# A change to a kernel

A Trainium2 kernel in raw Bass. Each change is traced through the code before it is run; then its result is given, and at the end why.

## The inputs

From the reference program:

~~~python
kernel_name = 'mk_macaron_d1_jaxref_r8_57b42b'
~~~

The reference program's inputs, by name, type and shape:

~~~text
L0_attn_x: float32 [32, 256, 128]
L0_attn_W_qk: float32 [128, 256]
L0_attn_b_qk: float32 [256]
L0_attn_W_v: float32 [128, 256]
L0_attn_b_v: float32 [256]
L0_attn_W_g: float32 [128, 256]
L0_attn_b_g: float32 [256]
L0_attn_W_o: float32 [256, 128]
L0_attn_b_o: float32 [128]
L0_ffn_Wfc_s: float32 [128, 512]
L0_ffn_bfc_s: float32 [512]
L0_ffn_Wproj_s: float32 [512, 128]
L0_ffn_bproj_s: float32 [128]
L0_ffn_Wr: float32 [128, 8]
L0_ffn_Wfc: float32 [8, 128, 512]
L0_ffn_bfc: float32 [8, 512]
L0_ffn_Wproj: float32 [8, 512, 128]
L0_ffn_bproj: float32 [8, 128]
~~~

## The kernel

This version passes the check below. Parts that the changes do not touch are left out, as marked.

~~~python
from contextlib import ExitStack
import numpy as np
import concourse.bass as bass
from concourse import mybir
F32 = mybir.dt.float32
F32R = mybir.dt.float32r
U32 = mybir.dt.uint32
ALU = mybir.AluOpType
ACT = mybir.ActivationFunctionType
AX = mybir.AxisListType
ds = bass.ds
P = 128
SEQ = 256
HEADS, KD, VD = 16, 8, 16
VB = HEADS * VD
HID = 512
NE = 8
EX = NE + 1
TOK = 512
SUB = TOK // P
CH = HID // P
LN_EPS = 1e-5
RMS_EPS = float(np.finfo(np.float32).eps)
DENOM_LO, DENOM_HI = 1.0, 50000.0
H_RING, HL_RING, UP_RING, Y_RING, T_RING = 3, 6, 3, 3, 2
CAUSAL = 3 * P
C_ID, C_IOTA, C_QLOW, C_KLOW, C_END = 0, P, P + NE, P + NE + 1, P + NE + 2
def ffn_phase(nc, m, name, load, store):
    tiles = m["tokens"] // TOK
    ctx = ExitStack()
    with ctx:
        def sb(n, shape, dt=F32):
            return ctx.enter_context(nc.sbuf_tensor(f"{name}_{n}", shape, dt))
        def pb(n):
            return ctx.enter_context(nc.psum_tensor(f"{name}_{n}", [P, 512], F32))
        def sem(n):
            return ctx.enter_context(nc.semaphore(f"{name}_{n}"))
        x, w_hi, w_lo, const = m["x"], m["w_hi"], m["w_lo"], m["const"]
        wr, b_up, b_down = sb("wr", [P, NE]), sb("b_up", [P, EX * CH]), sb("b_down", [EX, P])
        ident = const[:, C_ID:C_ID + P]
# ... lines 41 to 73 left out
        t_ps = pb("t")
        r_ps = pb("r")
# ... lines 76 to 83 left out
        acc_turned, x_updated = sem("acc_turned"), sem("x_updated")
# ... lines 85 to 89 left out
        STATS = 2 * SUB
        ROUTER = 7 + 2 * SUB
        block = ctx.enter_context(nc.Block())
        def first(t):
            return isinstance(t, int) and t == 0
# ... lines 95 to 291 left out
            def prep_stats(t):
                if load:
                    if isinstance(t, int) and t < 2:
                        dve.wait_ge((loaded_x0, loaded_x1)[t], 16)
                    else:
                        dve.wait_ge(loaded_x, 16)
                if not first(t):
                    dve.wait_ge(rstd_done, t)
                    dve.wait_ge(xn_done, SUB * t)
                for j in range(SUB):
                    dve.bn_stats(stats[:, j, :], x[:, ds(SUB * t + j, 1), :].squeeze(1)).then_inc(stats_step, 1)
                dve.wait_ge(stats_step, STATS * t + SUB)
                dve.memset(carrier[:], 0.0)
                for j in range(SUB):
                    dve.bn_aggr(mv[:, j, :], stats[:, j, :]).then_inc(stats_step, 1)
            def prep_normalise(t):
                dve.wait_ge(rstd_done, t + 1)
                dve.wait_ge(stats_step, STATS * (t + 1))
                if not first(t):
                    dve.wait_ge(xn_turned, t)
                for j in range(SUB):
                    dve.tensor_scalar(xn[:, j, :], x[:, ds(SUB * t + j, 1), :].squeeze(1), mv[:, j, 0:1],
                                      rstd[:, j:j + 1], ALU.subtract, ALU.mult).then_inc(xn_done, 1)
# ... lines 315 to 377 left out
            def update(t):
                dve.wait_ge(acc_turned, t + 1)
                rows = x[:, ds(SUB * t, SUB), :].rearrange("p j c -> p (j c)")
                dve.scalar_tensor_tensor(rows, t_ps[:], 0.5, rows, ALU.mult, ALU.add).then_inc(x_updated, 1)
# ... lines 382 to 428 left out
        def _(pool):
            def prep_rstd(t):
                pool.wait_ge(stats_step, STATS * (t + 1))
                if not first(t):
                    pool.wait_ge(xn_done, SUB * t)
                pool.tensor_tensor(veps[:], mv[:, :, 1], eps[:], ALU.add).then_inc(var_eps, 1)
                pool.wait_ge(var_eps, t + 1)
                pool.tensor_tensor(rstd[:], veps[:], half_neg[:], ALU.pow).then_inc(rstd_done, 1)
            def router_exp(t):
                pool.wait_ge(router_step, ROUTER * t + 2 + 2 * SUB)
                pool.tensor_tensor(egap[:], euler[:], gap[:], ALU.pow).then_inc(egap_done, 1)
            def add(t, e):
                pool.wait_ge(y_taken, EX * t + e + 1)
                if not first(t) or e > 1:
                    pool.wait_ge(acc_added, NE * t + e - 1)
                pool.tensor_tensor(acc[:], acc[:], gated[e % T_RING][:], ALU.add).then_inc(acc_added, 1)
            def tile(t, prep=True):
                for e in range(EX):
                    if e >= 2:
                        add(t, e - 1)
                    elif e == 0 and not first(t):
                        add(t - 1, EX - 1)
                    if prep:
                        if e == 1:
                            prep_rstd(t + 1)
                        if e == 4:
                            router_exp(t + 1)
            pool.wait_ge(preset, 1)
            prep_rstd(0)
            router_exp(0)
            tile(0)
            with pool.Fori(1, tiles - 1) as t:
                tile(t)
            tile(tiles - 1, prep=False)
            add(tiles - 1, EX - 1)
PAIRS = HEADS // 2
QT = 4
S_RING, M_RING, A_RING, F_RING = 2, 2, 2, 2
def retention_phase(nc, m):
    seqs = m["tokens"] // SEQ
    TB = SEQ // P
    ctx = ExitStack()
    with ctx:
        def sb(n, shape, dt=F32):
            return ctx.enter_context(nc.sbuf_tensor(f"ret_{n}", shape, dt))
        def pb(n, shape):
            return ctx.enter_context(nc.psum_tensor(f"ret_{n}", shape, F32))
        def sem(n):
            return ctx.enter_context(nc.semaphore(f"ret_{n}"))
        x, const = m["x"], m["const"]
        ident = const[:, C_ID:C_ID + P]
        mask = sb("mask", [P, HEADS, CAUSAL])
        wqk_hi = sb("wqk_hi", [P, 2 * QT * P], F32R)
        wqk_lo = sb("wqk_lo", [P, 2 * QT * P], F32R)
        wvg_hi = sb("wvg_hi", [P, 2 * VB], F32R)
        wvg_lo = sb("wvg_lo", [P, 2 * VB], F32R)
        wo = sb("wo", [P, VB // P, P])
        bqk = sb("bqk", [P, 2 * QT])
        bvg = sb("bvg", [P, 2 * VB])
        bo = sb("bo", [P, P])
        f = sb("f", [P, F_RING, 2, SEQ])
        qk = [sb(f"qk{i}", [P, 2 * QT, SEQ], F32R) for i in range(2)]
        vg = [sb(f"vg{i}", [P, TB, 2 * VB]) for i in range(2)]
        masked = [sb(f"masked{i}", [P, 2, CAUSAL]) for i in range(M_RING)]
        absed = [sb(f"absed{i}", [P, 2, CAUSAL]) for i in range(A_RING)]
        abs_hi = [sb(f"abs_hi{i}", [P, 2, CAUSAL], F32R) for i in range(A_RING)]
# ... lines 495 to 505 left out
        carrier = sb("carrier", [P, 1])
        half_neg = sb("half_neg", [P, TB * HEADS])
        ones = sb("ones", [P, 1])
        r_sb = [sb(f"r_sb{i}", [P, TB * VB]) for i in range(2)]
        square = sb("square", [P, TB * VB])
        denom = sb("denom", [P, TB * HEADS])
        ssum = sb("ssum", [P, TB * HEADS])
        gated_t = square
        s_ps = pb("s", [P, S_RING, 2, 512])
        r_ps = pb("r", [P, TB * VB])
        a_ps = pb("a", [P, 512])
        t_ps = pb("t", [P, 512])
        p_ps = pb("p", [P, 2, SEQ])
        loaded, loaded_mask = sem("loaded"), sem("loaded_mask")
        split_hi, split_lo, preset = sem("split_hi"), sem("split_lo"), sem("preset")
        stats_step, var_eps, rstd_done, xn_done = sem("stats_step"), sem("var_eps"), sem("rstd_done"), sem("xn_done")
        bias_added = sem("bias_added")
        xn_turned, x_hi_done, x_lo_done = sem("xn_turned"), sem("x_hi_done"), sem("x_lo_done")
        projected, f_done, qk_hi, qk_done, vg_done = sem("projected"), sem("f_done"), sem("qk_hi"), sem("qk_done"), sem("vg_done")
        scored, mask_done, mixed = sem("scored"), sem("mask_done"), sem("mixed")
        abs_done, abs_hi_done, abs_lo_done, summed = sem("abs_done"), sem("abs_hi_done"), sem("abs_lo_done"), sem("summed")
        sums_taken, sums_turned = sem("sums_taken"), sem("sums_turned")
        r_taken, square_done = sem("r_taken"), sem("square_done")
        norm_step, rms_done, r_gated, norm_applied = sem("norm_step"), sem("rms_done"), sem("r_gated"), sem("norm_applied")
        gated_turned, gated_t_done, out_done, x_updated = sem("gated_turned"), sem("gated_t_done"), sem("out_done"), sem("x_updated")
        STATS, NORM = 2 * TB, 4
        VG_ITEMS = TB
        ITEMS = QT + VG_ITEMS
        block = ctx.enter_context(nc.Block())
        def first(b):
            return isinstance(b, int) and b == 0
        @block.sync
        def _(sp):
            for dst, src in ((f[:].rearrange("p r k s -> p (r k s)"), m["w_qk_dram"]),
                             (vg[0][:, 0, :], m["w_vg_dram"]), (wo[:], m["w_o_dram"]), (bqk[:], m["b_qk_dram"]),
                             (bvg[:], m["b_vg_dram"].partition_broadcast(P)),
                             (bo[:], m["b_o_dram"].partition_broadcast(P))):
                sp.dma_start(dst, src).then_inc(loaded, 16)
            sp.dma_start(mask[:], m["mask_dram"]).then_inc(loaded_mask, 16)
        @block.tensor
        def _(pe):
            def turn(b):
                pe.wait_ge(xn_done, TB * (b + 1))
                if not isinstance(b, int) or b > 3:
                    pe.wait_ge(x_updated, b - 3)
                for j in range(TB):
                    last = pe.transpose(t_ps[:, j * P:(j + 1) * P], xn[:, j, :], ident)
                last.then_inc(xn_turned, 1)
            def project_qk(b, g):
                if g == 0:
                    pe.wait_ge(x_lo_done, b + 1)
                if not first(b) or g:
                    wait_bank(b, g)
                for k in range(2):
# ... lines 560 to 562 left out
                    last = pe.matmul(p_ps[:, k, :], wqk_lo[:, cols], x_hi[:], start=False, stop=True)
                last.then_inc(projected, 1)
            def project_vg(b, j):
                wait_bank(b, QT + j)
                out = p_ps[:].rearrange("p a b -> p (a b)")
                hi, lo = x_hi[:, j * P:(j + 1) * P], x_lo[:, j * P:(j + 1) * P]
                pe.matmul(out, hi, wvg_hi[:], start=True, stop=False)
                pe.matmul(out, hi, wvg_lo[:], start=False, stop=False)
                pe.matmul(out, lo, wvg_hi[:], start=False, stop=True).then_inc(projected, 1)
# ... lines 572 to 578 left out
            def scores(b, par, p):
                pe.wait_ge(qk_done, QT * b + p // 2 + 1)
                if not first(b) or p >= S_RING:
                    pe.wait_ge(mask_done, PAIRS * b + p - S_RING + 1)
                for i in range(2):
                    g, j = (2 * p + i) // 4, (2 * p + i) % 4
# ... lines 585 to 587 left out
                    last = pe.matmul(s_ps[:, p % S_RING, i, SEQ:2 * SEQ], k[:, 0:P], q, start=True, stop=True)
                last.then_inc(scored, 1)
            def mix(b, par, p):
                pe.wait_ge(mask_done, PAIRS * b + p + 1)
                if p == 0:
                    pe.wait_ge(vg_done, VG_ITEMS * (b + 1))
                    if not first(b):
                        pe.wait_ge(square_done, b)
                for i in range(2):
                    h = 2 * p + i
                    v0, v1 = (vg[par][:, j, h * VD:(h + 1) * VD] for j in range(TB))
                    o0, o1 = (r_ps[:, j * VB + h * VD:j * VB + (h + 1) * VD] for j in range(TB))
                    src = masked[p % M_RING]
                    pe.matmul(o0, src[:, i, P:2 * P], v0, start=True, stop=True)
                    pe.matmul(o1, src[:, i, 2 * P:3 * P], v0, start=True, stop=False)
                    last = pe.matmul(o1, src[:, i, 0:P], v1, start=False, stop=True)
                last.then_inc(mixed, 1)
            def add_up(b, p):
                pe.wait_ge(abs_lo_done, PAIRS * b + p + 1)
                if p == 0 and not first(b):
                    pe.wait_ge(sums_taken, b)
                for i in range(2):
                    h = 2 * p + i
                    one = pick[:, HEADS - 1 - h:HEADS - 1 - h + P]
                    out = a_ps[:, 0:CAUSAL]
                    pe.matmul(out, one, abs_hi[p % A_RING][:, i, :], start=(h == 0), stop=False)
                    last = pe.matmul(out, one, abs_lo[p % A_RING][:, i, :], start=False, stop=(h == HEADS - 1))
                last.then_inc(summed, 1)
            def turn_sums(b):
                pe.wait_ge(sums_taken, b + 1)
                if isinstance(b, int) and b >= seqs - 2:
                    pe.wait_ge(x_updated, b - 1)
                else:
                    pe.wait_ge(x_lo_done, b + 3)
                one = ident[0:HEADS, 0:HEADS]
                pe.matmul(t_ps[:, 0:HEADS], sums[:, P:2 * P], one, start=True, stop=True)
                pe.matmul(t_ps[:, HEADS:2 * HEADS], sums[:, 2 * P:3 * P], one, start=True, stop=False)
                pe.matmul(t_ps[:, HEADS:2 * HEADS], sums[:, 0:P], one, start=False, stop=True).then_inc(sums_turned, 1)
            def turn_gated(b, par):
                pe.wait_ge(norm_applied, b + 1)
                if isinstance(b, int) and b == seqs - 1:
                    pe.wait_ge(x_updated, b)
                else:
                    pe.wait_ge(norm_step, NORM * (b + 1) + 1)
                for j in range(TB):
                    for k in range(VB // P):
                        last = pe.transpose(t_ps[:, k * SEQ + j * P:k * SEQ + (j + 1) * P],
                                            r_sb[par][:, j * VB + k * P:j * VB + (k + 1) * P], ident)
                last.then_inc(gated_turned, 1)
            def project_out(b):
                pe.wait_ge(gated_t_done, b + 1)
                for j in range(TB):
                    for k in range(VB // P):
                        last = pe.matmul(t_ps[:, j * P:(j + 1) * P], gated_t[:, k * SEQ + j * P:k * SEQ + (j + 1) * P],
                                         wo[:, k, :], start=(k == 0), stop=(k == VB // P - 1))
                last.then_inc(out_done, 1)
            def sequence(b, par, prep=True):
                for p in range(PAIRS):
                    scores(b, par, p)
                    if p:
                        mix(b, par, p - 1)
                    elif not first(b):
                        mix(b - 1, 1 - par, PAIRS - 1)
                    if p >= 2:
                        add_up(b, p - 2)
                    elif not first(b):
                        add_up(b - 1, PAIRS - 2 + p)
                    if prep:
                        if p == 0:
                            turn(b + 1)
                        elif p <= QT:
                            project_qk(b + 1, p - 1)
                        elif p <= ITEMS:
                            project_vg(b + 1, p - QT - 1)
                    if not first(b):
                        if p == 2:
                            turn_sums(b - 1)
                    if not isinstance(b, int) or b > 1:
                        if p == 4:
                            turn_gated(b - 2, par)
                        if p == 5:
                            project_out(b - 2)
            pe.wait_ge(preset, 3)
            pe.wait_ge(split_lo, 2)
            turn(0)
            for g in range(QT):
# ... lines 674 to 683 left out
            mix(seqs - 1, 1, PAIRS - 1)
            add_up(seqs - 1, PAIRS - 2)
            add_up(seqs - 1, PAIRS - 1)
            turn_sums(seqs - 1)
            turn_gated(seqs - 2, 0)
            project_out(seqs - 2)
            turn_gated(seqs - 1, 1)
            project_out(seqs - 1)
        @block.scalar
        def _(act):
            def take_x(b):
                act.wait_ge(xn_turned, b + 1)
                if not first(b):
                    act.wait_ge(projected, ITEMS * b)
                act.activation(x_hi[:], t_ps[:, 0:SEQ], ACT.Copy).then_inc(x_hi_done, 1)
            def take_qk(b, g):
                act.wait_ge(projected, ITEMS * b + g + 1)
                if not first(b) or g >= F_RING:
                    act.wait_ge(qk_done, QT * b + g - F_RING + 1)
                for k in range(2):
                    act.activation(f[:, g % F_RING, k, :], p_ps[:, k, :], ACT.Identity,
                                   bias=bqk[:, 2 * g + k:2 * g + k + 1]).then_inc(f_done, 1)
            def magnitudes(b, p):
                act.wait_ge(mask_done, PAIRS * b + p + 1)
                if not first(b) or p >= A_RING:
                    act.wait_ge(abs_lo_done, PAIRS * b + p - A_RING + 1)
                act.activation(absed[p % A_RING][:], masked[p % M_RING][:], ACT.Abs).then_inc(abs_done, 1)
                act.wait_ge(abs_done, PAIRS * b + p + 1)
                if not first(b) or p >= A_RING:
                    act.wait_ge(summed, PAIRS * b + p - A_RING + 1)
                act.activation(abs_hi[p % A_RING][:], absed[p % A_RING][:], ACT.Copy).then_inc(abs_hi_done, 1)
            def take_r(b, par):
                act.wait_ge(mixed, PAIRS * (b + 1))
                if not isinstance(b, int) or b > 1:
                    act.wait_ge(gated_turned, b - 1)
                act.activation(r_sb[par][:], r_ps[:], ACT.Copy).then_inc(r_taken, 1)
                if not isinstance(b, int) or b > 1:
                    act.wait_ge(out_done, b - 1)
                act.activation(square[:], r_ps[:], ACT.Square).then_inc(square_done, 1)
            def take_sums(b):
                act.wait_ge(summed, PAIRS * (b + 1))
                if not first(b):
                    act.wait_ge(sums_turned, b)
                act.activation(sums[:], a_ps[0:HEADS, 0:CAUSAL], ACT.Copy).then_inc(sums_taken, 1)
            def take_gated(b):
                act.wait_ge(gated_turned, b + 1)
                act.wait_ge(norm_step, NORM * (b + 1) + 3 if not isinstance(b, int) or b < seqs - 1
                            else NORM * (b + 1))
                act.activation(gated_t[:], t_ps[:], ACT.Copy).then_inc(gated_t_done, 1)
            def sequence(b, par, prep=True):
                for p in range(PAIRS):
                    if p == 2 and not first(b):
                        take_sums(b - 1)
                    magnitudes(b, p)
                    if p == 0 and not first(b):
                        take_r(b - 1, 1 - par)
                    if prep:
                        if p == 0:
                            take_x(b + 1)
                        elif p <= QT:
                            take_qk(b + 1, p - 1)
                    if p == 5 and (not isinstance(b, int) or b > 1):
                        take_gated(b - 2)
            act.wait_ge(loaded, 96)
            act.activation(wqk_hi[:], f[:].rearrange("p r k s -> p (r k s)"), ACT.Copy).then_inc(split_hi, 1)
            act.activation(wvg_hi[:], vg[0][:, 0, :], ACT.Copy).then_inc(split_hi, 1)
            take_x(0)
            act.wait_ge(split_lo, 2)
            for g in range(QT):
                take_qk(0, g)
            sequence(0, 0)
            sequence(1, 1)
            with act.Fori(1, seqs // 2 - 1) as two:
                sequence(2 * two, 0)
                sequence(2 * two + 1, 1)
            sequence(seqs - 2, 0)
            sequence(seqs - 1, 1, prep=False)
            take_r(seqs - 1, 1)
            take_sums(seqs - 1)
            take_gated(seqs - 2)
            take_gated(seqs - 1)
        @block.vector
        def _(dve):
            def prep_stats(b):
                if not first(b):
                    dve.wait_ge(rstd_done, b)
                    dve.wait_ge(xn_done, TB * b)
                for j in range(TB):
                    dve.bn_stats(stats[:, j, :], x[:, ds(TB * b + j, 1), :].squeeze(1)).then_inc(stats_step, 1)
                dve.wait_ge(stats_step, STATS * b + TB)
                dve.memset(carrier[:], 0.0)
                for j in range(TB):
                    dve.bn_aggr(mv[:, j, :], stats[:, j, :]).then_inc(stats_step, 1)
            def prep_normalise(b):
# ... lines 778 to 781 left out
                for j in range(TB):
                    dve.tensor_scalar(xn[:, j, :], x[:, ds(TB * b + j, 1), :].squeeze(1), mv[:, j, 0:1],
                                      rstd[:, j:j + 1], ALU.subtract, ALU.mult).then_inc(xn_done, 1)
            def split_x(b):
                dve.wait_ge(x_hi_done, b + 1)
                dve.tensor_tensor(x_lo[:], t_ps[:, 0:SEQ], x_hi[:].bitcast(F32), ALU.subtract).then_inc(x_lo_done, 1)
            def split_qk(b, par, g):
                dve.wait_ge(qk_hi, QT * b + g + 1)
                for k in range(2):
                    part = qk[par][:, 2 * g + k, :]
                    low = const[:, C_QLOW + k:C_QLOW + k + 1]
                    last = dve.scalar_tensor_tensor(part, part.bitcast(F32), low, f[:, g % F_RING, k, :], ALU.mult, ALU.add)
                last.then_inc(qk_done, 1)
            def take_vg(b, par, j):
                dve.wait_ge(projected, ITEMS * b + QT + j + 1)
                if not first(b) and not (isinstance(b, int) and b < 2):
                    dve.wait_ge(mixed, PAIRS * (b - 1))
                    dve.wait_ge(r_gated, b - 1)
                dve.tensor_tensor(vg[par][:, j, :], p_ps[:].rearrange("p a b -> p (a b)"), bvg[:], ALU.add)\
                   .then_inc(vg_done, 1)
            def apply_mask(b, p):
                dve.wait_ge(scored, PAIRS * b + p + 1)
                if not first(b) or p >= M_RING:
                    dve.wait_ge(mixed, PAIRS * b + p - M_RING + 1)
                    dve.wait_ge(abs_done, PAIRS * b + p - M_RING + 1)
                dve.tensor_tensor(masked[p % M_RING][:], s_ps[:, p % S_RING, :, P:4 * P], mask[:, 2 * p:2 * p + 2, :],
                                  ALU.mult).then_inc(mask_done, 1)
            def abs_low(b, p):
                dve.wait_ge(abs_hi_done, PAIRS * b + p + 1)
                if not first(b) or p >= A_RING:
                    dve.wait_ge(summed, PAIRS * b + p - A_RING + 1)
                dve.tensor_tensor(abs_lo[p % A_RING][:], absed[p % A_RING][:], abs_hi[p % A_RING][:].bitcast(F32),
                                  ALU.subtract).then_inc(abs_lo_done, 1)
            def norm_denominator(b):
                base = NORM * b
                dve.wait_ge(sums_turned, b + 1)
                if not first(b):
                    dve.wait_ge(norm_step, base)
                dve.tensor_scalar(denom[:], t_ps[:, 0:TB * HEADS], DENOM_LO, DENOM_HI, ALU.max, ALU.min).then_inc(norm_step, 1)
                dve.wait_ge(norm_step, base + 1)
                dve.scalar_tensor_tensor(denom[:], denom[:], RMS_EPS, denom[:], ALU.mult, ALU.mult).then_inc(norm_step, 1)
                dve.wait_ge(square_done, b + 1)
                if not first(b):
                    dve.wait_ge(norm_applied, b)
                dve.tensor_reduce(ssum[:], square[:].rearrange("p (h d) -> p h d", d=VD), AX.X, ALU.add).then_inc(norm_step, 1)
                dve.wait_ge(norm_step, base + 3)
                dve.scalar_tensor_tensor(ssum[:], ssum[:], 1.0 / VD, denom[:], ALU.mult, ALU.add).then_inc(norm_step, 1)
            def norm_apply(b, par):
                wide = r_sb[par][:].rearrange("p (h d) -> p h d", d=VD)
                dve.wait_ge(r_gated, b + 1)
                dve.wait_ge(rms_done, b + 1)
                dve.tensor_tensor(wide, wide, ssum[:].unsqueeze(2).to_broadcast([P, TB * HEADS, VD]), ALU.mult)\
                   .then_inc(norm_applied, 1)
            def update(b):
                dve.wait_ge(out_done, b + 1)
                dve.wait_ge(bias_added, b + 1)
                rows = x[:, ds(TB * b, TB), :].rearrange("p j c -> p (j c)")
                dve.tensor_tensor(rows, t_ps[:, 0:SEQ], rows, ALU.add).then_inc(x_updated, 1)
            def sequence(b, par, prep=True):
                for p in range(PAIRS):
                    apply_mask(b, p)
                    if p:
                        abs_low(b, p - 1)
                    elif not first(b):
                        abs_low(b - 1, PAIRS - 1)
                    if prep:
                        if p == 0:
                            split_x(b + 1)
                        elif 2 <= p <= QT + 1:
                            split_qk(b + 1, 1 - par, p - 2)
                        if p == 5 or p == 6:
                            take_vg(b + 1, 1 - par, p - 5)
                        if p == 6 and not is_second_last(b):
                            prep_stats(b + 2)
                        if p == 7 and not is_second_last(b):
                            prep_normalise(b + 2)
                    if not first(b):
                        if p == 3:
                            norm_denominator(b - 1)
                        if p == 7:
                            norm_apply(b - 1, 1 - par)
                    if p == 5 and (not isinstance(b, int) or b > 1):
                        update(b - 2)
            def is_second_last(b):
                return isinstance(b, int) and b == seqs - 2
            dve.memset(half_neg[:], -0.5)
            dve.memset(eps[:], LN_EPS).then_inc(preset, 1)
            dve.memset(pick[:].bitcast(F32), 0.0).then_inc(preset, 1)
            dve.wait_ge(preset, 2)
            dve.memset(pick[:, HEADS - 1:HEADS].bitcast(F32), 1.0)
            dve.memset(ones[:], 1.0).then_inc(preset, 1)
            prep_stats(0)
            prep_normalise(0)
            for k, (lo, src, hi) in enumerate(((wqk_lo, f[:].rearrange("p r k s -> p (r k s)"), wqk_hi),
                                               (wvg_lo, vg[0][:, 0, :], wvg_hi))):
                dve.wait_ge(split_hi, k + 1)
                dve.tensor_tensor(lo[:], src, hi[:].bitcast(F32), ALU.subtract).then_inc(split_lo, 1)
            dve.wait_ge(split_lo, 2)
            split_x(0)
            for g in range(QT):
# ... lines 882 to 892 left out
            sequence(seqs - 2, 0)
            sequence(seqs - 1, 1, prep=False)
            abs_low(seqs - 1, PAIRS - 1)
            norm_denominator(seqs - 1)
            update(seqs - 2)
            norm_apply(seqs - 1, 1)
            update(seqs - 1)
        @block.gpsimd
        def _(pool):
            def prep_rstd(b):
                pool.wait_ge(stats_step, STATS * (b + 1))
                if not first(b):
                    pool.wait_ge(xn_done, TB * b)
                pool.tensor_tensor(veps[:], mv[:, :, 1], eps[:], ALU.add).then_inc(var_eps, 1)
                pool.wait_ge(var_eps, b + 1)
                pool.tensor_tensor(rstd[:], veps[:], half_neg[:, 0:TB], ALU.pow).then_inc(rstd_done, 1)
            def add_bias(b):
                pool.wait_ge(xn_done, TB * (b + 1))
                rows = x[:, ds(TB * b, TB), :]
                pool.tensor_tensor(rows, rows, bo[:].unsqueeze(1).to_broadcast([P, TB, P]), ALU.add).then_inc(bias_added, 1)
            def qk_high(b, par, g):
                pool.wait_ge(f_done, 2 * (QT * b + g + 1))
                if not isinstance(b, int) or b > 1:
                    pool.wait_ge(scored, PAIRS * (b - 1))
                wide = [P, 2, SEQ]
                pool.tensor_tensor(qk[par][:, 2 * g:2 * g + 2, :], f[:, g % F_RING, :, :],
                                   ones[:].unsqueeze(2).to_broadcast(wide), ALU.mult).then_inc(qk_hi, 1)
            def apply_gates(b, par):
                pool.wait_ge(r_taken, b + 1)
                flat = r_sb[par][:].rearrange("p (j c) -> p j c", j=TB)
                pool.tensor_tensor(flat, flat, vg[par][:, :, VB:2 * VB], ALU.mult).then_inc(r_gated, 1)
            def rms_scale(b):
                pool.wait_ge(norm_step, NORM * b + 4)
                if not first(b):
                    pool.wait_ge(norm_applied, b)
                pool.tensor_tensor(ssum[:], ssum[:], half_neg[:], ALU.pow).then_inc(rms_done, 1)
            def sequence(b, par, prep=True):
                if not first(b):
                    apply_gates(b - 1, 1 - par)
                if prep:
                    for g in range(QT):
                        qk_high(b + 1, 1 - par, g)
                if not first(b):
                    rms_scale(b - 1)
                if prep:
                    if not (isinstance(b, int) and b == seqs - 2):
                        prep_rstd(b + 2)
                        add_bias(b + 2)
            pool.wait_ge(preset, 3)
            prep_rstd(0)
            pool.wait_ge(loaded, 96)
            add_bias(0)
            for g in range(QT):
                qk_high(0, 0, g)
            prep_rstd(1)
            add_bias(1)
            sequence(0, 0)
            sequence(1, 1)
            with pool.Fori(1, seqs // 2 - 1) as two:
                sequence(2 * two, 0)
                sequence(2 * two + 1, 1)
            sequence(seqs - 2, 0)
            sequence(seqs - 1, 1, prep=False)
            apply_gates(seqs - 1, 1)
            rms_scale(seqs - 1)
def build(nc, x, const, mask, w_qk, b_qk, w_vg, b_vg, w_o, b_o, wfc_s, wproj_s, wr, wfc, wproj, b_up, b_down,
# ... lines 959 to 961 left out
    with ctx:
        def sb(n, shape, dt=F32):
            return ctx.enter_context(nc.sbuf_tensor(n, shape, dt))
# ... lines 965 to 998 left out
def kernel(L0_attn_x, L0_attn_W_qk, L0_attn_b_qk, L0_attn_W_v, L0_attn_b_v, L0_attn_W_g, L0_attn_b_g,
# ... lines 1000 to 1026 left out
    for name, a in arrays.items():
        a = np.ascontiguousarray(a)
        feeds[f"in_{name}"] = a
        args.append(nc.dram_tensor(f"in_{name}", a.shape, mybir.dt.from_np(a.dtype), kind="ExternalInput").ap())
    args.append(nc.dram_tensor("gate_scratch", (NE, TOK), F32).ap())
    args.append(nc.dram_tensor("out", feeds["in_x"].shape, F32, kind="ExternalOutput").ap())
# ... lines 1033 to 1036 left out
~~~

## The check

Each version is built for the chip and then run in the instruction-level simulator with its race detector on. The run must end, and the outputs must be finite and agree with the reference within bounds. A version can fail by a data race, a semaphore race, a deadlock, NaN or inf, wrong values, a read of memory that it has not written, or a refusal by the build. The simulator fills memory that was never written with NaN and refuses most reads of bytes that still belong to an earlier tile.

## Change 1, to the kernel above

~~~diff
--- before.py
+++ after.py
@@ -463,7 +463,7 @@
             add(tiles - 1, EX - 1)
 PAIRS = HEADS // 2
 QT = 4
-S_RING, M_RING, A_RING, F_RING = 2, 2, 2, 2
+S_RING, M_RING, A_RING = 2, 2, 2
 def retention_phase(nc, m):
     seqs = m["tokens"] // SEQ
     TB = SEQ // P
@@ -486,9 +486,10 @@
         bqk = sb("bqk", [P, 2 * QT])
         bvg = sb("bvg", [P, 2 * VB])
         bo = sb("bo", [P, P])
-        f = sb("f", [P, F_RING, 2, SEQ])
+        f = sb("f", [P, 2, SEQ])
         qk = [sb(f"qk{i}", [P, 2 * QT, SEQ], F32R) for i in range(2)]
-        vg = [sb(f"vg{i}", [P, TB, 2 * VB]) for i in range(2)]
+        v = [sb(f"v{i}", [P, TB, PAIRS, 3, VD]) for i in range(2)]
+        gates = [sb(f"gates{i}", [P, TB, VB]) for i in range(2)]
         masked = [sb(f"masked{i}", [P, 2, CAUSAL]) for i in range(M_RING)]
         absed = [sb(f"absed{i}", [P, 2, CAUSAL]) for i in range(A_RING)]
         abs_hi = [sb(f"abs_hi{i}", [P, 2, CAUSAL], F32R) for i in range(A_RING)]
@@ -506,11 +507,14 @@
         carrier = sb("carrier", [P, 1])
         half_neg = sb("half_neg", [P, TB * HEADS])
         ones = sb("ones", [P, 1])
-        r_sb = [sb(f"r_sb{i}", [P, TB * VB]) for i in range(2)]
+        r_turned = sb("r_turned", [P, TB * VB])
+        r_sb = sb("r_sb", [P, TB * VB])
         square = sb("square", [P, TB * VB])
         denom = sb("denom", [P, TB * HEADS])
         ssum = sb("ssum", [P, TB * HEADS])
         gated_t = square
+        w_qk = mask[:].rearrange("p h c -> p (h c)")[:, 0:2 * QT * P]
+        w_vg = mask[:].rearrange("p h c -> p (h c)")[:, 2 * QT * P:2 * QT * P + 2 * VB]
         s_ps = pb("s", [P, S_RING, 2, 512])
         r_ps = pb("r", [P, TB * VB])
         a_ps = pb("a", [P, 512])
@@ -521,11 +525,11 @@
         stats_step, var_eps, rstd_done, xn_done = sem("stats_step"), sem("var_eps"), sem("rstd_done"), sem("xn_done")
         bias_added = sem("bias_added")
         xn_turned, x_hi_done, x_lo_done = sem("xn_turned"), sem("x_hi_done"), sem("x_lo_done")
-        projected, f_done, qk_hi, qk_done, vg_done = sem("projected"), sem("f_done"), sem("qk_hi"), sem("qk_done"), sem("vg_done")
+        projected, f_done, qk_done, vg_done = sem("projected"), sem("f_done"), sem("qk_done"), sem("vg_done")
         scored, mask_done, mixed = sem("scored"), sem("mask_done"), sem("mixed")
         abs_done, abs_hi_done, abs_lo_done, summed = sem("abs_done"), sem("abs_hi_done"), sem("abs_lo_done"), sem("summed")
         sums_taken, sums_turned = sem("sums_taken"), sem("sums_turned")
-        r_taken, square_done = sem("r_taken"), sem("square_done")
+        r_evicted, r_back, r_taken, square_done = sem("r_evicted"), sem("r_back"), sem("r_taken"), sem("square_done")
         norm_step, rms_done, r_gated, norm_applied = sem("norm_step"), sem("rms_done"), sem("r_gated"), sem("norm_applied")
         gated_turned, gated_t_done, out_done, x_updated = sem("gated_turned"), sem("gated_t_done"), sem("out_done"), sem("x_updated")
         STATS, NORM = 2 * TB, 4
@@ -536,18 +540,18 @@
             return isinstance(b, int) and b == 0
         @block.sync
         def _(sp):
-            for dst, src in ((f[:].rearrange("p r k s -> p (r k s)"), m["w_qk_dram"]),
-                             (vg[0][:, 0, :], m["w_vg_dram"]), (wo[:], m["w_o_dram"]), (bqk[:], m["b_qk_dram"]),
+            for dst, src in ((w_qk, m["w_qk_dram"]), (w_vg, m["w_vg_dram"]), (wo[:], m["w_o_dram"]), (bqk[:], m["b_qk_dram"]),
                              (bvg[:], m["b_vg_dram"].partition_broadcast(P)),
                              (bo[:], m["b_o_dram"].partition_broadcast(P))):
                 sp.dma_start(dst, src).then_inc(loaded, 16)
+            sp.wait_ge(split_lo, 2)
             sp.dma_start(mask[:], m["mask_dram"]).then_inc(loaded_mask, 16)
         @block.tensor
         def _(pe):
             def turn(b):
                 pe.wait_ge(xn_done, TB * (b + 1))
-                if not isinstance(b, int) or b > 3:
-                    pe.wait_ge(x_updated, b - 3)
+                if not isinstance(b, int) or b > 2:
+                    pe.wait_ge(square_done, b - 2)
                 for j in range(TB):
                     last = pe.transpose(t_ps[:, j * P:(j + 1) * P], xn[:, j, :], ident)
                 last.then_inc(xn_turned, 1)
@@ -592,15 +596,13 @@
                 if p == 0:
                     pe.wait_ge(vg_done, VG_ITEMS * (b + 1))
                     if not first(b):
-                        pe.wait_ge(square_done, b)
+                        pe.wait_ge(r_evicted, b)
+                rows, base = slice(32 * (p % 4), 32 * (p % 4) + 32), p // 4 * SEQ
                 for i in range(2):
-                    h = 2 * p + i
-                    v0, v1 = (vg[par][:, j, h * VD:(h + 1) * VD] for j in range(TB))
-                    o0, o1 = (r_ps[:, j * VB + h * VD:j * VB + (h + 1) * VD] for j in range(TB))
+                    v0, v1 = (v[par][:, j, p, i:i + 2, :].rearrange("p a d -> p (a d)") for j in range(TB))
                     src = masked[p % M_RING]
-                    pe.matmul(o0, src[:, i, P:2 * P], v0, start=True, stop=True)
-                    pe.matmul(o1, src[:, i, 2 * P:3 * P], v0, start=True, stop=False)
-                    last = pe.matmul(o1, src[:, i, 0:P], v1, start=False, stop=True)
+                    pe.matmul(r_ps[rows, base:base + SEQ], v0, src[:, i, P:3 * P], start=(i == 0), stop=False)
+                    last = pe.matmul(r_ps[rows, base + P:base + SEQ], v1, src[:, i, 0:P], start=False, stop=(i == 1))
                 last.then_inc(mixed, 1)
             def add_up(b, p):
                 pe.wait_ge(abs_lo_done, PAIRS * b + p + 1)
@@ -615,24 +617,32 @@
                 last.then_inc(summed, 1)
             def turn_sums(b):
                 pe.wait_ge(sums_taken, b + 1)
-                if isinstance(b, int) and b >= seqs - 2:
-                    pe.wait_ge(x_updated, b - 1)
+                if first(b):
+                    pe.wait_ge(x_lo_done, 3)
                 else:
-                    pe.wait_ge(x_lo_done, b + 3)
+                    pe.wait_ge(x_updated, b)
                 one = ident[0:HEADS, 0:HEADS]
                 pe.matmul(t_ps[:, 0:HEADS], sums[:, P:2 * P], one, start=True, stop=True)
                 pe.matmul(t_ps[:, HEADS:2 * HEADS], sums[:, 2 * P:3 * P], one, start=True, stop=False)
                 pe.matmul(t_ps[:, HEADS:2 * HEADS], sums[:, 0:P], one, start=False, stop=True).then_inc(sums_turned, 1)
-            def turn_gated(b, par):
+            def turn_r(b):
+                pe.wait_ge(r_evicted, b + 1)
+                pe.wait_ge(norm_step, NORM * b + 1)
+                for j in range(TB):
+                    for k in range(VB // P):
+                        last = pe.transpose(t_ps[:, j * VB + k * P:j * VB + (k + 1) * P],
+                                            r_turned[:, k * SEQ + j * P:k * SEQ + (j + 1) * P], ident)
+                last.then_inc(r_back, 1)
+            def turn_gated(b):
                 pe.wait_ge(norm_applied, b + 1)
-                if isinstance(b, int) and b == seqs - 1:
-                    pe.wait_ge(x_updated, b)
+                if isinstance(b, int) and b >= seqs - 3:
+                    pe.wait_ge(square_done, b + 1)
                 else:
-                    pe.wait_ge(norm_step, NORM * (b + 1) + 1)
+                    pe.wait_ge(x_lo_done, b + 4)
                 for j in range(TB):
                     for k in range(VB // P):
                         last = pe.transpose(t_ps[:, k * SEQ + j * P:k * SEQ + (j + 1) * P],
-                                            r_sb[par][:, j * VB + k * P:j * VB + (k + 1) * P], ident)
+                                            r_sb[:, j * VB + k * P:j * VB + (k + 1) * P], ident)
                 last.then_inc(gated_turned, 1)
             def project_out(b):
                 pe.wait_ge(gated_t_done, b + 1)
@@ -660,12 +670,14 @@
                         elif p <= ITEMS:
                             project_vg(b + 1, p - QT - 1)
                     if not first(b):
+                        if p == 3:
+                            turn_sums(b - 1)
+                        if p == 4:
+                            turn_r(b - 1)
+                    if not isinstance(b, int) or b > 1:
+                        if p == 1:
+                            turn_gated(b - 2)
                         if p == 2:
-                            turn_sums(b - 1)
-                    if not isinstance(b, int) or b > 1:
-                        if p == 4:
-                            turn_gated(b - 2, par)
-                        if p == 5:
                             project_out(b - 2)
             pe.wait_ge(preset, 3)
             pe.wait_ge(split_lo, 2)
@@ -684,10 +696,11 @@
             mix(seqs - 1, 1, PAIRS - 1)
             add_up(seqs - 1, PAIRS - 2)
             add_up(seqs - 1, PAIRS - 1)
+            turn_gated(seqs - 2)
+            project_out(seqs - 2)
             turn_sums(seqs - 1)
-            turn_gated(seqs - 2, 0)
-            project_out(seqs - 2)
-            turn_gated(seqs - 1, 1)
+            turn_r(seqs - 1)
+            turn_gated(seqs - 1)
             project_out(seqs - 1)
         @block.scalar
         def _(act):
@@ -696,12 +709,17 @@
                 if not first(b):
                     act.wait_ge(projected, ITEMS * b)
                 act.activation(x_hi[:], t_ps[:, 0:SEQ], ACT.Copy).then_inc(x_hi_done, 1)
-            def take_qk(b, g):
+            def take_qk(b, par, g):
                 act.wait_ge(projected, ITEMS * b + g + 1)
-                if not first(b) or g >= F_RING:
-                    act.wait_ge(qk_done, QT * b + g - F_RING + 1)
+                if not isinstance(b, int) or b > 1:
+                    act.wait_ge(scored, PAIRS * (b - 1))
                 for k in range(2):
-                    act.activation(f[:, g % F_RING, k, :], p_ps[:, k, :], ACT.Identity,
+                    act.activation(qk[par][:, 2 * g + k, :], p_ps[:, k, :], ACT.Identity,
+                                   bias=bqk[:, 2 * g + k:2 * g + k + 1])
+                if not first(b) or g:
+                    act.wait_ge(qk_done, QT * b + g)
+                for k in range(2):
+                    act.activation(f[:, k, :], p_ps[:, k, :], ACT.Identity,
                                    bias=bqk[:, 2 * g + k:2 * g + k + 1]).then_inc(f_done, 1)
             def magnitudes(b, p):
                 act.wait_ge(mask_done, PAIRS * b + p + 1)
@@ -712,14 +730,19 @@
                 if not first(b) or p >= A_RING:
                     act.wait_ge(summed, PAIRS * b + p - A_RING + 1)
                 act.activation(abs_hi[p % A_RING][:], absed[p % A_RING][:], ACT.Copy).then_inc(abs_hi_done, 1)
-            def take_r(b, par):
+            def evict_r(b):
                 act.wait_ge(mixed, PAIRS * (b + 1))
-                if not isinstance(b, int) or b > 1:
-                    act.wait_ge(gated_turned, b - 1)
-                act.activation(r_sb[par][:], r_ps[:], ACT.Copy).then_inc(r_taken, 1)
-                if not isinstance(b, int) or b > 1:
-                    act.wait_ge(out_done, b - 1)
-                act.activation(square[:], r_ps[:], ACT.Square).then_inc(square_done, 1)
+                if not first(b):
+                    act.wait_ge(r_back, b)
+                act.activation(r_turned[:], r_ps[:], ACT.Copy).then_inc(r_evicted, 1)
+            def take_r(b):
+                act.wait_ge(r_back, b + 1)
+                if not first(b):
+                    act.wait_ge(gated_turned, b)
+                act.activation(r_sb[:], t_ps[:], ACT.Copy).then_inc(r_taken, 1)
+                if not first(b):
+                    act.wait_ge(out_done, b)
+                act.activation(square[:], t_ps[:], ACT.Square).then_inc(square_done, 1)
             def take_sums(b):
                 act.wait_ge(summed, PAIRS * (b + 1))
                 if not first(b):
@@ -727,8 +750,7 @@
                 act.activation(sums[:], a_ps[0:HEADS, 0:CAUSAL], ACT.Copy).then_inc(sums_taken, 1)
             def take_gated(b):
                 act.wait_ge(gated_turned, b + 1)
-                act.wait_ge(norm_step, NORM * (b + 1) + 3 if not isinstance(b, int) or b < seqs - 1
-                            else NORM * (b + 1))
+                act.wait_ge(norm_step, NORM * (b + 1))
                 act.activation(gated_t[:], t_ps[:], ACT.Copy).then_inc(gated_t_done, 1)
             def sequence(b, par, prep=True):
                 for p in range(PAIRS):
@@ -736,21 +758,22 @@
                         take_sums(b - 1)
                     magnitudes(b, p)
                     if p == 0 and not first(b):
-                        take_r(b - 1, 1 - par)
+                        evict_r(b - 1)
                     if prep:
                         if p == 0:
                             take_x(b + 1)
                         elif p <= QT:
-                            take_qk(b + 1, p - 1)
-                    if p == 5 and (not isinstance(b, int) or b > 1):
+                            take_qk(b + 1, 1 - par, p - 1)
+                    if p == 4 and not first(b):
+                        take_r(b - 1)
+                    if p == 1 and (not isinstance(b, int) or b > 1):
                         take_gated(b - 2)
             act.wait_ge(loaded, 96)
-            act.activation(wqk_hi[:], f[:].rearrange("p r k s -> p (r k s)"), ACT.Copy).then_inc(split_hi, 1)
-            act.activation(wvg_hi[:], vg[0][:, 0, :], ACT.Copy).then_inc(split_hi, 1)
+            act.activation(wqk_hi[:], w_qk, ACT.Copy).then_inc(split_hi, 1)
+            act.activation(wvg_hi[:], w_vg, ACT.Copy).then_inc(split_hi, 1)
             take_x(0)
-            act.wait_ge(split_lo, 2)
             for g in range(QT):
-                take_qk(0, g)
+                take_qk(0, 0, g)
             sequence(0, 0)
             sequence(1, 1)
             with act.Fori(1, seqs // 2 - 1) as two:
@@ -758,9 +781,10 @@
                 sequence(2 * two + 1, 1)
             sequence(seqs - 2, 0)
             sequence(seqs - 1, 1, prep=False)
-            take_r(seqs - 1, 1)
+            evict_r(seqs - 1)
+            take_gated(seqs - 2)
             take_sums(seqs - 1)
-            take_gated(seqs - 2)
+            take_r(seqs - 1)
             take_gated(seqs - 1)
         @block.vector
         def _(dve):
@@ -786,18 +810,22 @@
                 dve.wait_ge(x_hi_done, b + 1)
                 dve.tensor_tensor(x_lo[:], t_ps[:, 0:SEQ], x_hi[:].bitcast(F32), ALU.subtract).then_inc(x_lo_done, 1)
             def split_qk(b, par, g):
-                dve.wait_ge(qk_hi, QT * b + g + 1)
+                dve.wait_ge(f_done, 2 * (QT * b + g + 1))
                 for k in range(2):
                     part = qk[par][:, 2 * g + k, :]
                     low = const[:, C_QLOW + k:C_QLOW + k + 1]
-                    last = dve.scalar_tensor_tensor(part, part.bitcast(F32), low, f[:, g % F_RING, k, :], ALU.mult, ALU.add)
+                    last = dve.scalar_tensor_tensor(part, part.bitcast(F32), low, f[:, k, :], ALU.mult, ALU.add)
                 last.then_inc(qk_done, 1)
             def take_vg(b, par, j):
                 dve.wait_ge(projected, ITEMS * b + QT + j + 1)
                 if not first(b) and not (isinstance(b, int) and b < 2):
                     dve.wait_ge(mixed, PAIRS * (b - 1))
                     dve.wait_ge(r_gated, b - 1)
-                dve.tensor_tensor(vg[par][:, j, :], p_ps[:].rearrange("p a b -> p (a b)"), bvg[:], ALU.add)\
+                flat = p_ps[:].rearrange("p a b -> p (a b)")
+                pairs = "p (q i d) -> p q i d"
+                dve.tensor_tensor(v[par][:, j, :, 0:3:2, :], flat[:, 0:VB].rearrange(pairs, q=PAIRS, i=2),
+                                  bvg[:, 0:VB].rearrange(pairs, q=PAIRS, i=2), ALU.add)
+                dve.tensor_tensor(gates[par][:, j, :], flat[:, VB:2 * VB], bvg[:, VB:2 * VB], ALU.add)\
                    .then_inc(vg_done, 1)
             def apply_mask(b, p):
                 dve.wait_ge(scored, PAIRS * b + p + 1)
@@ -820,14 +848,17 @@
                 dve.tensor_scalar(denom[:], t_ps[:, 0:TB * HEADS], DENOM_LO, DENOM_HI, ALU.max, ALU.min).then_inc(norm_step, 1)
                 dve.wait_ge(norm_step, base + 1)
                 dve.scalar_tensor_tensor(denom[:], denom[:], RMS_EPS, denom[:], ALU.mult, ALU.mult).then_inc(norm_step, 1)
+            def norm_power(b):
+                base = NORM * b
+                dve.wait_ge(norm_step, base + 2)
                 dve.wait_ge(square_done, b + 1)
                 if not first(b):
                     dve.wait_ge(norm_applied, b)
                 dve.tensor_reduce(ssum[:], square[:].rearrange("p (h d) -> p h d", d=VD), AX.X, ALU.add).then_inc(norm_step, 1)
                 dve.wait_ge(norm_step, base + 3)
                 dve.scalar_tensor_tensor(ssum[:], ssum[:], 1.0 / VD, denom[:], ALU.mult, ALU.add).then_inc(norm_step, 1)
-            def norm_apply(b, par):
-                wide = r_sb[par][:].rearrange("p (h d) -> p h d", d=VD)
+            def norm_apply(b):
+                wide = r_sb[:].rearrange("p (h d) -> p h d", d=VD)
                 dve.wait_ge(r_gated, b + 1)
                 dve.wait_ge(rms_done, b + 1)
                 dve.tensor_tensor(wide, wide, ssum[:].unsqueeze(2).to_broadcast([P, TB * HEADS, VD]), ALU.mult)\
@@ -849,8 +880,8 @@
                             split_x(b + 1)
                         elif 2 <= p <= QT + 1:
                             split_qk(b + 1, 1 - par, p - 2)
-                        if p == 5 or p == 6:
-                            take_vg(b + 1, 1 - par, p - 5)
+                        if p == 6 or p == 7:
+                            take_vg(b + 1, 1 - par, p - 6)
                         if p == 6 and not is_second_last(b):
                             prep_stats(b + 2)
                         if p == 7 and not is_second_last(b):
@@ -858,22 +889,26 @@
                     if not first(b):
                         if p == 3:
                             norm_denominator(b - 1)
-                        if p == 7:
-                            norm_apply(b - 1, 1 - par)
-                    if p == 5 and (not isinstance(b, int) or b > 1):
-                        update(b - 2)
+                        if p == 5:
+                            norm_power(b - 1)
+                    if not isinstance(b, int) or b > 1:
+                        if p == 0:
+                            norm_apply(b - 2)
+                        if p == 2:
+                            update(b - 2)
             def is_second_last(b):
                 return isinstance(b, int) and b == seqs - 2
             dve.memset(half_neg[:], -0.5)
             dve.memset(eps[:], LN_EPS).then_inc(preset, 1)
+            for i in range(2):
+                dve.memset(v[i][:, :, :, 1, :], 0.0)
             dve.memset(pick[:].bitcast(F32), 0.0).then_inc(preset, 1)
             dve.wait_ge(preset, 2)
             dve.memset(pick[:, HEADS - 1:HEADS].bitcast(F32), 1.0)
             dve.memset(ones[:], 1.0).then_inc(preset, 1)
             prep_stats(0)
             prep_normalise(0)
-            for k, (lo, src, hi) in enumerate(((wqk_lo, f[:].rearrange("p r k s -> p (r k s)"), wqk_hi),
-                                               (wvg_lo, vg[0][:, 0, :], wvg_hi))):
+            for k, (lo, src, hi) in enumerate(((wqk_lo, w_qk, wqk_hi), (wvg_lo, w_vg, wvg_hi))):
                 dve.wait_ge(split_hi, k + 1)
                 dve.tensor_tensor(lo[:], src, hi[:].bitcast(F32), ALU.subtract).then_inc(split_lo, 1)
             dve.wait_ge(split_lo, 2)
@@ -893,9 +928,11 @@
             sequence(seqs - 2, 0)
             sequence(seqs - 1, 1, prep=False)
             abs_low(seqs - 1, PAIRS - 1)
+            norm_apply(seqs - 2)
+            update(seqs - 2)
             norm_denominator(seqs - 1)
-            update(seqs - 2)
-            norm_apply(seqs - 1, 1)
+            norm_power(seqs - 1)
+            norm_apply(seqs - 1)
             update(seqs - 1)
         @block.gpsimd
         def _(pool):
@@ -910,17 +947,10 @@
                 pool.wait_ge(xn_done, TB * (b + 1))
                 rows = x[:, ds(TB * b, TB), :]
                 pool.tensor_tensor(rows, rows, bo[:].unsqueeze(1).to_broadcast([P, TB, P]), ALU.add).then_inc(bias_added, 1)
-            def qk_high(b, par, g):
-                pool.wait_ge(f_done, 2 * (QT * b + g + 1))
-                if not isinstance(b, int) or b > 1:
-                    pool.wait_ge(scored, PAIRS * (b - 1))
-                wide = [P, 2, SEQ]
-                pool.tensor_tensor(qk[par][:, 2 * g:2 * g + 2, :], f[:, g % F_RING, :, :],
-                                   ones[:].unsqueeze(2).to_broadcast(wide), ALU.mult).then_inc(qk_hi, 1)
             def apply_gates(b, par):
                 pool.wait_ge(r_taken, b + 1)
-                flat = r_sb[par][:].rearrange("p (j c) -> p j c", j=TB)
-                pool.tensor_tensor(flat, flat, vg[par][:, :, VB:2 * VB], ALU.mult).then_inc(r_gated, 1)
+                flat = r_sb[:].rearrange("p (j c) -> p j c", j=TB)
+                pool.tensor_tensor(flat, flat, gates[par][:], ALU.mult).then_inc(r_gated, 1)
             def rms_scale(b):
                 pool.wait_ge(norm_step, NORM * b + 4)
                 if not first(b):
@@ -929,10 +959,6 @@
             def sequence(b, par, prep=True):
                 if not first(b):
                     apply_gates(b - 1, 1 - par)
-                if prep:
-                    for g in range(QT):
-                        qk_high(b + 1, 1 - par, g)
-                if not first(b):
                     rms_scale(b - 1)
                 if prep:
                     if not (isinstance(b, int) and b == seqs - 2):
@@ -942,8 +968,6 @@
             prep_rstd(0)
             pool.wait_ge(loaded, 96)
             add_bias(0)
-            for g in range(QT):
-                qk_high(0, 0, g)
             prep_rstd(1)
             add_bias(1)
             sequence(0, 0)
~~~

### Trace

1. The diff, hunk by hunk.
 - `F_RING` goes; `f` becomes `[P, 2, SEQ]`.
 - `vg` becomes `v` `[P, TB, PAIRS, 3, VD]` and `gates` `[P, TB, VB]`, two of each.
 - `r_sb` becomes single; `r_turned` is new; `w_qk` and `w_vg` are views of `mask`.
 - Semaphore `qk_hi` goes; `r_evicted` and `r_back` are new.
 - The mask DMA waits for `split_lo`.
 - PE: `turn`, `turn_sums` and `turn_gated` get new waits on `t_ps`; `mix` writes `r_ps` transposed; `turn_r` is new; call slots move.
 - ACT: `take_qk` writes `qk` and `f`; `evict_r` is new; `take_r` reads `t_ps`.
 - DVE: `split_qk` waits on `f_done`; `take_vg` is two ops; `norm_power` is split off; calls move; the middle slots of `v` are zeroed.
 - Pool: `qk_high` goes; gates are read from `gates`.

2. Space per partition. `f` falls from 4096 to 2048 bytes. `vg` took 8192; `v` takes 2·768·4 = 6144 and `gates` 2·512·4 = 4096, together 10240. Two `r_sb` (4096) become `r_sb` and `r_turned` (4096). The net change is 0 bytes. PSUM is unchanged.

3. Weights inside `mask`. Views cover columns 0:1024 and 1024:1536 of 6144, the sizes `f` and `vg[0][:, 0, :]` used to hold. Can the mask DMA overwrite them early? ACT reads both before `split_hi` 2, DVE reads them after `split_hi`, and SP waits `split_lo` ≥ 2, so every reader has finished. ACT no longer needs `split_lo` before `take_qk(0, 0, g)`, because `f` no longer holds weights. The `loaded_mask` wait is in lines left out.

4. `take_qk(b, par, g)`. For b = 2, `scored` ≥ 8 covers scores(0), the last readers of `qk[0]`. `f` is overwritten only after `qk_done` ≥ 4b+g, that is after split_qk of the previous group. The `qk` writes carry no increment: are they visible to DVE? The later `f` writes carry `f_done`; the Trainium skill gives ScalarE a strict FIFO queue, with attached updates firing on completion, and DVE waits `f_done` ≥ 2(4b+g+1). The value is the F32R rounding of the same sum that Pool used to make, and split_qk still rewrites it as `part*low + f`. `wait_bank` is left out; if it counts `f_done`, that still follows both reads of `p_ps`.

5. `v` layout. Slots are head 2p, zero, head 2p+1. For i=0, `i:i+2` gives [v, 0]; for i=1, [0, v]. Flattened that is 32 contiguous columns. The zeros are written in the DVE prologue ahead of the later `preset` increments and well before `vg_done`. `0:3:2` leaves steps 48, 32, 1: three free dims, and a tensor_tensor takes three 3-D patterns. Only one input is in PSUM. Input views `(q i d)` are [8, 2, 16], matching the output.

6. `mix`. Output is 32 partitions at 0, 32, 64 or 96, columns 0:256 or 256:512 of the one-bank `r_ps`. The old code shows that masked columns P:2P and 2P:3P are key block 0 against query blocks 0 and 1, and 0:P is block 1 against query block 1. So `v0` with P:3P writes 256 columns and `v1` with 0:P adds to the second 128. Does `start` harm another group? p=4 clears bits in p=0's quadrant, but only bits, and p=0's group has closed by then. Within a pair, `start` falls on i=0 only; that write covers all 256 columns and all 32 partitions, so the next three accumulate. The zero half leaves the other head's rows correct. The start partitions are the column tiles the Trainium skill allows.

7. Transposing back. Partition 32(p%4)+16i+d and column half p//4 hold feature 32p+16i+d = k·128+partition. `turn_r` moves `k*SEQ+j*P` to `j*VB+k*P`, exactly the token-major layout of the old `r_sb`. `r_turned` is rewritten only after `r_back` ≥ b; `mix(b, 0)` waits `r_evicted` ≥ b.

8. Who owns `t_ps`? In a middle sequence b PE writes: turn(b+1), turn_gated(b-2), project_out(b-2), turn_sums(b-1), turn_r(b-1).
 - turn(b+1) waits `square_done` ≥ b-1, the last read of turn_r(b-2).
 - turn_gated(b-2) waits `x_lo_done` ≥ b+2, which is split_x(b+1), itself after take_x.
 - project_out waits `gated_t_done`.
 - turn_sums(b-1) waits `x_updated` ≥ b-1, which is update(b-2).
 - turn_r(b-1) waits `norm_step` ≥ 4(b-1)+1, after `denom` was read out.

 First trips: turn(2) has no `t_ps` wait, but needs `xn_done` 6, from prep_normalise(2), behind split_x(1) on DVE's queue. turn_sums(0) waits `x_lo_done` 3, split_x(2). turn(3) waits `square_done` 1.

 Last trips: turn_gated(seqs-4) waits `x_lo_done` seqs, and turn(seqs-1) ran in that sequence. turn_gated(seqs-3) has no turn before it and waits `square_done` seqs-2, the right count; seqs-2 and seqs-1 likewise wait for the preceding turn_r.

9. `r_sb`, `square`, `ssum`, `denom`. take_r(b) writes `r_sb` after `gated_turned` b and `square` after `out_done` b, so turn_gated(b-1) and project_out(b-1) have read them. take_gated(b) writes `square` after `norm_step` 4(b+1), past the reduce. norm_power(b) rewrites `ssum` after `norm_applied` b; `denom` is rewritten after `norm_step` 4b. rms_scale and norm_apply still wait for each other's results.

10. `gates` and `v` reuse. take_vg(b) waits `mixed` 8(b-1) and `r_gated` b-1, covering mix(b-2) and apply_gates(b-2). Its first op has no increment, but the second on the same in-order queue carries `vg_done`.

11. Is there a cycle? Within sequence b: PE p=0 turn → ACT take_x → DVE split_x, norm_apply(b-2) → PE p=1 turn_gated → ACT p=1 take_gated → PE p=2 project_out → DVE p=2 update → PE p=3 turn_sums (needs ACT p=2 take_sums, fed by PE p=1 add_up) → DVE p=3 norm_denominator → PE p=4 turn_r → ACT p=4 take_r → DVE p=5 norm_power and Pool apply_gates, rms_scale → DVE p=6 take_vg and prep_stats → Pool prep_rstd → DVE p=7 prep_normalise. Every arrow goes to the same or a later slot.

12. Tighter slots. ACT p=g+1 needs split_qk(g-1) at DVE p=g+1, which needs take_qk(g-1) at ACT p=g: no loop. take_vg moved to p=6, 7: project_vg(1) at PE p=6 may need take_vg(0) at DVE p=6. Before that DVE needs scores(6) and mix(4), both issued earlier on PE, and magnitudes(5), which needs add_up(3) at PE p=5. It closes.

13. Epilogue. PE: mix, add_up twice, turn_gated(seqs-2), project_out, turn_sums, turn_r, turn_gated, project_out. ACT: evict_r, take_gated(seqs-2), take_sums, take_r, take_gated. DVE: abs_low, norm_apply(seqs-2), update, norm_denominator, norm_power, norm_apply, update. The three orders agree; the final `turn_sums` waits `x_updated` seqs-1, supplied by update(seqs-2).

14. Weighing. No printed line shows a fault. What remains is a builder rule on the 32-column fp32 tiles or the strided `v` view, and the lines left out. The riskiest access is the shared `t_ps` bank between `turn_r` and the next `turn`; `pe.wait_ge(square_done, b - 2)` closes it. The forecast is that the version passes.

Verdict before the run: it passes the check (chance of passing: 86 in 100).

### Result

The version passed the check.

## Why change 1 passed

A near version deadlocked:

~~~text
DeadlockException: Deadlock detected!
simulate(): machine quiescent with 12 timeline(s) still parked — deadlock:
  Core 0: ACT waits for PE, PE waits for ACT.
  The program has branches, so an instruction said to be still to come may never run.
  Core 0: ACT is stuck at I-3972 (EventSemaphore, just before kernel.py:714): ret_xn_turned (Sem153) is 2 and must be >= 3. PE I-2793 (Matmult, kernel.py:556) would add 1, but comes 1 instruction after I-2792, where PE is stuck; 3 more instructions would add to it.
[cut]
~~~

From that version to this one:

~~~diff
--- before.py
+++ after.py
@@ -551,6 +551,6 @@
             def turn(b):
                 pe.wait_ge(xn_done, TB * (b + 1))
-                if not isinstance(b, int) or b > 1:
-                    pe.wait_ge(square_done, b - 1)
+                if not isinstance(b, int) or b > 2:
+                    pe.wait_ge(square_done, b - 2)
                 for j in range(TB):
                     last = pe.transpose(t_ps[:, j * P:(j + 1) * P], xn[:, j, :], ident)
@@ -636,8 +636,5 @@
             def turn_gated(b):
                 pe.wait_ge(norm_applied, b + 1)
-                if isinstance(b, int) and b == seqs - 1:
-                    pe.wait_ge(square_done, seqs)
-                elif isinstance(b, int) and b == seqs - 2:
-                    pe.wait_ge(x_lo_done, seqs)
+                if isinstance(b, int) and b >= seqs - 3:
                     pe.wait_ge(square_done, b + 1)
                 else:
@@ -758,5 +755,5 @@
             def sequence(b, par, prep=True):
                 for p in range(PAIRS):
-                    if p == 3 and not first(b):
+                    if p == 2 and not first(b):
                         take_sums(b - 1)
                     magnitudes(b, p)
~~~

Rule, from the code: a PE wait may name only an ACT increment that ACT reaches without needing what PE issues after that wait.

The place where the near version stopped is `turn`. In `sequence(b)` at p = 0 it prepares b+1, so `pe.wait_ge(square_done, b - 2)` asks for b-1, supplied by `take_r(b-2)` at p = 4 of the preceding sequence.

The near version guarded b > 1 with `pe.wait_ge(square_done, b - 1)`. In `sequence(1)`, `turn(2)` needs `square_done` 1. Only `take_r(0)` at p = 4 gives it, behind ACT's `take_x(2)`, which waits `xn_turned` 3. The message shows this: `ret_xn_turned` is 2, and PE is one instruction before the `Matmult` that adds 1.

The other two hunks remove later deadlocks (not run). With `take_sums` at p = 3, `add_up(b, 0)` at PE p = 2 waits `sums_taken` ahead of `project_qk(b+1, 1)`, which ACT's `take_qk` at p = 2 needs. The near `turn_gated(seqs-3)` falls to `else`; if that body is the printed `x_lo_done, b + 4`, it asks for seqs+1, while `split_x` gives only seqs.

On a chip. No chip run of this version is shown, and a pass in the simulator leaves that open.

The trace in hindsight. The forecast was right. Step 8 decided it: it counts `square_done` for `turn` and treats the last `turn_gated` calls separately, `seqs-3` included. Two closures were incomplete. Step 8 tests `square_done` as protection of `t_ps`, without showing that `take_r(b-2)` already ran in the preceding sequence. Step 11's chain omits `add_up(b, 0)` waiting for `sums_taken`; it holds because `take_sums` at ACT p = 2 stands ahead of that slot's `magnitudes`, which waits for `add_up(b, 0)` through `summed`, and of its `take_qk`. The pass settles the doubts in step 14 about the 32-column fp32 tiles and the strided `v` view for build and simulator, and the left-out lines for this check. Steps 3 and 4 left `loaded_mask` and `wait_bank` open.

To carry over. When a change moves stages between slots of software-pipelined engine queues, place every wait beside the slot and iteration of its increment, and check that the incrementing engine needs nothing issued behind that wait. Recount the last iterations, where the awaited total may never be reached.
